# A change to a kernel

A Trainium2 kernel in raw Bass. Each change is traced through the code before it is run; then its result is given, and at the end why.

## The inputs

The reference program's inputs, by name, type and shape:

~~~text
x: float32 [6250, 128]
src: int32 [200000]
dst: int32 [200000]
edge_attr_32: float32 [200000, 32]
L0_gnn_W1: float32 [128, 128]
L0_gnn_b1: float32 [128]
L0_gnn_W2: float32 [128, 128]
L0_gnn_b2: float32 [128]
L1_gnn_W1: float32 [160, 128]
L1_gnn_b1: float32 [128]
L1_gnn_W2: float32 [256, 128]
L1_gnn_b2: float32 [128]
~~~

## The kernel

This version passes the check below. Parts that the changes do not touch are left out, as marked.

~~~python
import itertools
from contextlib import ExitStack
import concourse.bass as bass
from concourse import mybir
F32 = mybir.dt.float32
F32R = mybir.dt.float32r
BF16 = mybir.dt.bfloat16
F16 = mybir.dt.float16
I32 = mybir.dt.int32
ALU = mybir.AluOpType
ACT = mybir.ActivationFunctionType
AX = mybir.AxisListType
P = 128
N = 6250
E = 200000
D = 128
DE = 32
GB = 4
NG = 13
NB = GB * NG
NP = NB * P
GN = GB * P
TC = 4
CE = TC * P
SLOTS = 8
# ... lines 26 to 56 left out
RANGES = 24
RT = 32
DT = RANGES * RT
ROW_WORDS = DE + 2
RANGE_ROWS = P * SB
PERM_ROWS = RANGES * RANGE_ROWS + DT * P
# ... lines 63 to 66 left out
UNIT_TILES = [4, 3] * 7
DU = len(UNIT_TILES)
LO_UNITS = 4
LO_PARTS = -(-DU // LO_UNITS)
LO_BLOCKS = sum(UNIT_TILES[:LO_UNITS])
LO_TURNED_AT = (7, DU + 10)
LO_LOADED_AT = ({DU - 4: (0, 1), DU - 2: (2,), DU: (3,)}, {2 * DU - 1: (0, 1), 2 * DU: (2,), 2 * DU + 1: (3,)})
FIRST_TURN = DT // (SLOTS * TC)
PAIRS = RANGES // 2
PAIR_UNITS = 2 * DU
PAIR_TURNS = 2
PAIR_CHUNKS = PAIR_TURNS * SLOTS
LAST_CHUNKS = (TURNS - FIRST_TURN) * SLOTS - (PAIRS - 1) * PAIR_CHUNKS
MESSAGE_CHUNKS = (PAIRS - 1) * PAIR_CHUNKS + LAST_CHUNKS
PAIR_STEPS = PAIR_UNITS + 2
# ... lines 82 to 87 stand in the diff
SPLITS = [tuple(half_visits[k:k + 2]) for k in range(0, len(half_visits), 2)] + [(k,) for n, k in WHOLE_RUNS for _ in range(n)]
SPLITS += (NW - len(SPLITS)) * [(1, 1)]
VISITS = [sum(k) for k in SPLITS]
KEYS_OF_VISIT = [KEYS // len(SPLITS[w]) for w in range(NW) for _ in range(VISITS[w])]
UNITS = -(-sum(VISITS) // UNIT)
# ... lines 93 to 108 left out
assert NP >= SB * P - 1 + P and TARGETS < SB * P and EP >= E and NCH % SLOTS == 0 and NT % (2 * HT) == 0
assert STRIPS % 2 == 1 and LAST_WIDTH % W == 0 and len(VISITS) == NW and KEYS <= 512 and SB == 12 * SEGS + 1 and STRIP % P == 0
assert SEG % BANKS == 0
assert DT % (SLOTS * TC) == 0 and LAST_CHUNKS % SLOTS == 0 and RANGES % 2 == 0 and DU % 2 == 0 and sum(UNIT_TILES) == SB and RT % 2 == 0
assert DT * P >= RANGE_ROWS
assert RANGES % 2 == 0 and LO_BLOCKS * P * 2 <= RT * ROW_WORDS * 4
assert all((b - a) * SB <= 512 for a, b in TILE_GROUPS) and RT * P < OWN_EDGE and RANGES % RANK_BATCH == 0
assert sum(PACED) + sum(PHASED) == RANGES and P % UNIT == 0
def build(nc, t, out):
    with ExitStack() as ctx:
# ... lines 119 to 135 left out
        ident, iota, partition, spare_row = consts[:, 0:P], consts[:, P:2 * P], consts[:, 2 * P:2 * P + 1], consts[:, 2 * P + 1:kept]
# ... lines 137 to 149 left out
        edge_w = sb("edge_w", [P, TC, D])
        upd_w = sb("upd_w", [P, 2, D])
        bias_row = sb("bias_row", [P, D])
        agg = sb("agg", [P, NP])
        count = sb("count", [P, NB])
        degree = sb("degree", [P, NB])
        dinv = sb("dinv", [P, NB])
        inv_count = sb("inv_count", [P, NB])
        region_a = sb("region_a", [P, SB * STRIP])
        dst_rel = sb("dst_rel", [P, NT])
        with ExitStack() as overlaid:
            def beside(name, shape, dt=F32):
# ... lines 162 to 167 stand in the diff
            a = used[0]
            used[0] += columns
            assert used[0] <= SB * STRIP
            return region_a[:, a:a + columns].bitcast(dt)
        dst_i = carve(NT, I32)
        part_i = carve(NT, I32)
# ... lines 174 to 176 left out
        hot_hi = carve(HT * NB, BF16).rearrange("p (s t n) -> p s t n", s=2, t=HT)
        tile_min = carve(NT, I32)
        tile_max = carve(NT, I32)
        rows_i = carve(CQ * CE, I32)
# ... lines 181 to 186 left out
        h2 = region_a[:, SB * STRIP - NP:SB * STRIP]
        attr = carve(SLOTS * P).rearrange("p (s d) -> p s d", s=SLOTS)
        landed = [carve(SB * ROW_WORDS, I32).rearrange("p (b c) -> p b c", c=ROW_WORDS) for _ in range(2)]
        block_lo_i = carve(SB, I32)
# ... lines 191 to 193 left out
        message_rows = carve(NT - DT, I32)
        x_first = -(-(NP - SB * STRIP // 2) // P) * P
        assert used[0] <= SB * STRIP - NP and 0 < x_first < NP
        parts = region_b[:].bitcast(BF16).rearrange("p (h k d) -> p h k d", h=NB, k=PARTS)
        visit_edges = region_a[:, VB * 2 * P:VB * 4 * P].bitcast(I32).rearrange("p (v k e) -> p v k e", v=VB, k=2)
        node_tiles = region_b[:, 0:SB * P].rearrange("p (b e) -> p b e", b=SB)
        x1 = region_b[:, 0:NB * D].rearrange("p (b d) -> p b d", d=D)
        a = SB * P
        blank = region_b[:, a:a + SB * ROW_WORDS].bitcast(I32)
        a += SB * ROW_WORDS
        block_of_edge = region_b[:, a:a + DT // 2].bitcast(BF16)
        a += DT // 2
        edge_src = region_b[:, a:a + DT].bitcast(I32)
        a += DT
# ... lines 208 to 216 stand in the diff
        region_c = sb("region_c", [P, max(at_key + UNIT * KEYS, NB * D)])
        assert SB * 2 * D + WIDE_SLOTS * WIDE_BLOCKS * 2 * STRIP <= NB * PARTS * D // 2 + max(at_key + UNIT * KEYS, NB * D)
        visit_keys = region_c[:, 0:at_lo].bitcast(F16)
        visit_lo = region_c[:, at_lo:at_src].bitcast(BF16)
        hot_src = region_c[:, at_src:at_key].bitcast(BF16).rearrange("p (k s u) -> p k s u", k=2, u=UNIT)
# ... lines 222 to 232 left out
        messages_of = region_c[:, 0:NB * D].rearrange("p (b d) -> p b d", d=D)
        visit_plan = sb("visit_plan", [P, 2, VB], I32)
        visit_start = sb("visit_start", [P, VB], I32)
        visit_row = sb("visit_row", [P, VB], I32)
        starts = sb("starts", [P, 3, NB])
        starts_i = sb("starts_i", [NB, P], I32)
        ends_i = sb("ends_i", [SB, P], I32)
        per_node = sb("per_node", [SB, P])
        tile_of = sb("tile_of", [P, SB])
        tile_of_i = sb("tile_of_i", [P, SB], I32)
        below = sb("below", [P, SB])
        mixed_i = sb("mixed_i", [1, 1], I32)
        mixed_f = sb("mixed_f", [1, 1])
        chunk_window = sb("chunk_window", [1, 3, NCH], I32)
        row_min = sb("row_min", [P, CQ * TC], I32)
        row_max = sb("row_max", [P, CQ * TC], I32)
        found = sb("found", [P, 4])
        judged = sb("judged", [1, 4])
        flag = sb("flag", [1, 1], I32)
        idx = sb("idx", [P, 2, HALF * TC], I32)
        slot_of_edge = sb("slot_of_edge", [P, DT], I32)
        rows_or_lows = sb("rows_or_lows", [P, max(2 * RT * ROW_WORDS + P * UNIT, SB * P // 2)], I32)
# ... lines 255 to 261 left out
        range_base = sb("range_base", [P, RANGES + 1], I32)
        range_width = sb("range_width", [P, RANGES], I32)
        range_over = sb("range_over", [P, 2, RANGES])
        range_bad = sb("range_bad", [P, 1])
        rows = sb("rows", [P, SLOTS, TC * D])
        onehot = sb("onehot", [P, 2, TC, CW])
        onehot_x = sb("onehot_x", [P, TC, P])
        iota_x = sb("iota_x", [P, P])
# ... lines 270 to 275 stand in the diff
        rstd = sb("rstd", [P, 2, GB])
        eps = sb("eps", [P, 1])
        root = sb("root", [P, NB])
        atleast1 = iota_x[:, 0:NB]
# ... lines 280 to 289 left out
        rest = [onehot_x[:], onehot[:].rearrange("p k t n -> p (k t n)").rearrange("p (b d) -> p b d", d=D)]
        ps_sum = [ps("ps_sum0", [P, 512]), ps("ps_sum1", [P, 512])]
        ps_extra = ps("ps_extra", [P, 512])
# ... lines 293 to 295 left out
        ps_turn = ps("ps_turn", [P, 512])
        ps_node = ps("ps_node", [P, 512])
        ps_feat = ps("ps_feat", [P, 512])
        turn_bank, node_bank, own_bank = [ps_turn, ps_pre[0]], [ps_node, ps_pre[1]], [ps_feat, ps_extra]
        count_banks = [ps_pre[0], ps_pre[1], ps_turn, ps_extra]
# ... lines 301 to 338 left out
        G = {k: sem(f"node_{k}") for k in (
            "stats", "moments", "std", "normed", "turned", "sums", "back", "x1",
            "feat", "products", "tab", "biased", "own_turned", "own", "part", "rest", "h2")}
# ... lines 342 to 356 left out
        def gather_sems(name, every=True, apart=HALF):
            gathered = [sem(f"gathered_{s}_{name}") for s in range(SLOTS // apart)]
            return {"every": every, "apart": apart, "gathered": gathered} | {k: sem(f"{k}_{name}") for k in (
                "idx_a", "idx_b", "onehot", "summed", "added") + every * ("x_onehot", "x_summed", "x_added")}
        full_passes = [gather_sems(f"full_{n}") for n in range(2)]
        msg_pass = gather_sems("msg", True, 1)
        attr_loaded = [sem("attr_loaded_a"), sem("attr_loaded_b")]
        pre_ready = sem("pre_ready")
        rows_added = sem("rows_added")
# ... lines 366 to 372 stand in the diff
        def parts_upto(n, groups):
            return (NG * PARTS + groups) if n else groups * PARTS
        def widened_upto(k, p, engine):
            return k * WIDENED_BY.count(engine) + WIDENED_BY[:p].count(engine)
# ... lines 377 to 388 left out
        def unit_tiles(u):
            first = sum(UNIT_TILES[:u])
            return first, UNIT_TILES[u]
# ... lines 392 to 395 left out
        def mixed_of(engine):
            engine.wait_ge(edges_read, 1)
            return engine.value_load(mixed_i[0:1, 0:1], min_val=0, max_val=1)
# ... lines 399 to 430 left out
        def _(sp):
# ... lines 432 to 473 left out
            def load_attributes(turn, h):
                sp.dma_start(attr[:, h * HALF:(h + 1) * HALF],
                             t["attr_t"][:, bass.ds((turn + FIRST_TURN) * SLOTS + h * HALF, HALF)]).then_inc(attr_loaded[h], 16)
            def load_mixed():
                def load_pair(k, turns, last):
                    for i in range(turns):
                        for h in range(2):
                            sp.wait_ge(rows_added, k * PAIR_CHUNKS + (i * SLOTS + HALF * h + HALF + 2))
                            load_attributes(k * PAIR_TURNS + (i + 1), h)
                            if (i, h) == (1, 0) and not last:
                                sp.wait_ge(B["prepared"], k * 2 + 1)
                                sp.sem_inc(held["sp"], 1)
                                sp.wait_ge(B["staged"], k * PAIR_UNITS + DU)
                                load_blocks(k + 1, 0)
                    if not last:
                        sp.wait_ge(B["prepared"], k * 2 + 2)
                        sp.sem_inc(held["sp"], 1)
                        sp.wait_ge(B["staged"], k * PAIR_UNITS + PAIR_UNITS)
                        load_blocks(k + 1, 1)
                for j in range(2):
                    sp.wait_ge(scattered[j], RANGES // 2 * RT * 16)
# ... lines 495 to 497 left out
            def load_edges(e, messages=False):
# ... lines 499 to 503 left out
                with sp.Fori(0, TURNS) as i:
                    for h in range(2):
                        if messages:
                            sp.wait_ge(e["added"], i * SLOTS + HALF * (h + 1))
# ... lines 508 to 510 left out
                    for h in range(2):
                        for s in range(h * HALF, (h + 1) * HALF, e["apart"]):
                            sp.wait_ge(e["gathered"][s // e["apart"]], (i + 1) * (16 * TC * e["apart"]))
# ... lines 514 to 575 left out
        def _(pool):
            def gather_turn(e, n, i):
                for h in range(2):
                    pool.wait_ge(e["idx_" + "ab"[h]], i * 16 + 16)
                    for k in range(HALF * TC):
                        s, j = h * HALF + k // TC, k % TC
                        if j == 0:
                            pool.wait_ge(e["added"], i * SLOTS + s + 1)
# ... lines 584 to 591 left out
            def gather_messages():
                e = msg_pass
                pool.wait_ge(message_inputs_loaded, 16 * (TC + 1))
                for c in range(MESSAGE_CHUNKS):
                    s = c % SLOTS
                    for j in range(TC):
                        if j == 0:
                            pool.wait_ge(e["added"], c + 1)
# ... lines 600 to 637 left out
            with pool.If(mixed < 1):
                tiles = t["dst_rows"].rearrange("r q (t e) -> (r q t) e", e=P)
                for q, blocks in enumerate(SEARCHES):
                    pool.wait_ge(tiles_found, q + 1)
                    for b in blocks:
                        nc.gpsimd.indirect_dma_start(
                            node_tiles[:, b].bitcast(I32), None, tiles,
                            bass.IndirectOffsetOnAxis(ap=tile_of_i[:, b:b + 1], axis=0)).then_inc(node_tiles_gathered[q // 3], 16)
            pool.wait_ge(starts_moved, 16)
            for b in range(VB):
                nc.gpsimd.indirect_dma_start(
                    visit_start[:, b:b + 1], None, starts_dram,
                    bass.IndirectOffsetOnAxis(ap=visit_plan[:, 0, b:b + 1], axis=0)).then_inc(starts_gathered, 16)
            pool.wait_ge(visit_rows_ready, 1)
            for b in range(VB):
                nc.gpsimd.indirect_dma_start(
                    visit_edges[:, b].rearrange("p k e -> p (k e)"), None, t["edge_rows"],
                    bass.IndirectOffsetOnAxis(ap=visit_row[:, b:b + 1], axis=0)).then_inc(visits_gathered, 16)
            pool.wait_ge(blanked, 16 * (RANGES + 1))
            def full(n):
# ... lines 658 to 660 left out
                if n:
                    pool.wait_ge(G["rest"], NG * PARTS)
                gather(full_passes[n], n)
            ranges = iter(range(RANGES))
            for n in range(3):
# ... lines 666 to 674 left out
                if n == 1:
                    beside = [next(ranges) for _ in range(PACED[1])]
# ... lines 677 to 689 left out
        def _(pe):
            mm = nc.tensor.matmul
# ... lines 692 to 694 left out
            with pe.If(mixed > 0):
# ... lines 696 to 707 left out
                mm(ps_turn[:, 0:NB], above, count[:], start=True, stop=True).then_inc(counted, 1)
                mm(ps_feat[:, 0:NB], ones[:], count[:], start=True, stop=True).then_inc(counted, 1)
            rank_banks = [ps_pre[0], ps_pre[1], ps_turn, ps_feat]
            def sum_ranks(r):
                pe.wait_ge(rank_hot, r + 1)
                for c, (t0, t1) in enumerate(TILE_GROUPS):
# ... lines 714 to 717 left out
                    mm(out_cols, minus_upto[:], tile_first(block_hot[r % 2])[:, t0:t1], start=False, stop=True).then_inc(rank_summed, 1)
# ... lines 719 to 721 left out
            nc.tensor.transpose(ps_sum[0][0:NB, 0:P], starts[:, 0], ident).then_inc(starts_turned, 1)
            for r in range(RANKS_BEFORE_STARTS, RANKS_BEFORE_STARTS + 2):
                sum_ranks(r)
            with pe.If(mixed < 1):
                pe.wait_ge(per_node_ready, 1)
                nc.tensor.transpose(ps_sum[1][:, 0:SB], per_node[:], ident[0:SB, 0:SB]).then_inc(starts_turned, 1)
# ... lines 728 to 733 left out
            def node_phase(n):
# ... lines 735 to 766 left out
                for g in range(NG):
# ... lines 768 to 770 left out
                    if n == 2 and g == FIRST_LOWS_AT[1]:
                        pe.wait_ge(B["prepared"], 1)
                        mm(ps_sum[0][0:SB, 0:P], block_lo[0][:, 0:SB], ident_bf[:], start=True, stop=True).then_inc(B["lo_turned"], 1)
# ... lines 774 to 779 left out
            def sum_chunk(e, i, s, lhs):
# ... lines 781 to 791 left out
                pe.wait_ge(e["added"], c + 7)
# ... lines 793 to 795 left out
                last.then_inc(e["summed"], 1)
            def edge_turn(e, i, messages=False):
                def before(s):
                    if not messages and s % e["apart"] == 0:
                        pe.wait_ge(e["gathered"][s // e["apart"]], (i + 1) * (16 * TC * e["apart"]))
                    if messages:
# ... lines 802 to 804 left out
                        mm(ps_pre[s % 2][:], attr[:, s], edge_w[:].rearrange("p j d -> p (j d)"), start=True, stop=True).then_inc(pre_ready, 1)
# ... lines 806 to 848 left out
            def shared(n):
                pe.wait_ge(G["part"], parts_upto(n, NG))
                if n:
                    pe.wait_ge(G["rest"], NG * PARTS)
# ... lines 853 to 877 left out
            def full(n):
                pe.sem_inc(full_passes[n]["summed"], 2)
# ... lines 880 to 892 left out
            mm(ps_turn[0:1, 0:P], found[:, 0:1], ident, start=True, stop=True).then_inc(flag_ready, 1)
            mm(ps_extra[0:1, 0:1], found[:, 3:4], ones[:, 0:1], start=True, stop=True).then_inc(flag_ready, 1)
            pe.wait_ge(flag_ready, 4)
            flagged = pe.value_load(flag[0:1, 0:1], min_val=0, max_val=1)
# ... lines 897 to 903 left out
            def messages_mixed():
                e = msg_pass
                banks = [ps_node, ps_feat, ps_sum[1]]
                pe.sem_inc(e["summed"], 2)
                pe.sem_inc(B["pre"], 2)
                pe.sem_inc(B["summed"], 2)
                def products_of(k, c):
                    pe.wait_ge(rows_added, k * PAIR_CHUNKS + c + 2)
                    if c % HALF == 0:
                        pe.wait_ge(attr_loaded[c % SLOTS // HALF], (k * PAIR_TURNS + c // SLOTS) * 16 + 16)
                    for q in range(2):
                        for half in range(2):
                            part = slice(half * P // 2, (half + 1) * P // 2)
                            last = mm(pre_halves[:, half, q], attr[part, (c + q) % SLOTS],
                                      edge_w[part, half * 2:half * 2 + 2].rearrange("p j d -> p (j d)"), start=True, stop=True)
                    last.then_inc(pre_ready, 2)
                def sums_of(k, c):
                    pe.wait_ge(msgs_ready, k * PAIR_CHUNKS + c + 1)
                    pe.wait_ge(e["added"], k * PAIR_CHUNKS + c + SLOTS)
                    pe.wait_ge(e["onehot"], k * PAIR_CHUNKS + c + 1)
                    for j in range(TC):
                        last = mm(ps_sum[0][:, 0:CW], rows[:, c % SLOTS, j * D:(j + 1) * D], onehot[:, c % 2, j, 0:CW],
                                  start=(j == 0), stop=(j == TC - 1))
# ... lines 927 to 932 stand in the diff
                    n = unit_tiles(u % DU)[1]
                    pe.wait_ge(B["staged"], k * PAIR_UNITS + u + 1)
                    nc.tensor.transpose(banks[u % 3][0:n * DE, 0:P], unit_attr[u % 2][:, 0:n * DE], ident
                                        ).then_inc(B["turned"], 1)
                def block_products(k, u):
                    b0, n = unit_tiles(u % DU)
                    pe.wait_ge(B["attr"], k * PAIR_UNITS + u + 1)
                    mm(banks[u % 3][:, 0:n * D], attr_turned[u % 2][0:n * DE, :], edge_w[0:n * DE, 0:n].rearrange("p j d -> p (j d)"),
                       start=True, stop=False, skip_group_check=True)
                    pe.wait_ge(B["source"], k * PAIR_UNITS + u + 2)
                    for j in range(n):
                        last = mm(banks[u % 3][:, j * D:(j + 1) * D], source_hot[u % 2][:, j * P:(j + 1) * P], messages_of[:, b0 + j],
                                  start=False, stop=(j == n - 1), skip_group_check=True)
# ... lines 946 to 959 stand in the diff
                        if c is not None and c % 2 == 0 and (not last or c + 2 < chunks):
                            products_of(k, c + 2)
                        if u < PAIR_UNITS:
                            turn_attr(k, u)
                        if c is not None:
# ... lines 965 to 970 stand in the diff
                            turn_lows(k, 1)
                        if u == LO_TURNED_AT[1] and not last:
                            turn_lows(k + 1, 0)
                pe.wait_ge(B["msgs"], 2)
                products_of(0, 0)
# ... lines 976 to 981 stand in the diff
            with pe.If(flagged < 1):
                messages_mixed()
            with pe.If(flagged > 0):
                pe.sem_inc(msg_pass["summed"], 2)
                with pe.Fori(0, TURNS) as i:
                    edge_turn(msg_pass, i, True)
            for g in range(NG):
                pe.wait_ge(fin["free"], max(g, 1))
                for b in range(GB):
                    mm(node_bank[g % 2][:, b * D:(b + 1) * D], h2[:, g * GN + b * P:g * GN + (b + 1) * P], upd_w[:, 0],
                       start=True, stop=True)
                for b in range(GB):
                    last = mm(own_bank[g % 2][:, b * D:(b + 1) * D], agg[:, g * GN + b * P:g * GN + (b + 1) * P], upd_w[:, 1],
# ... lines 995 to 997 left out
        def _(act):
# ... lines 999 to 1002 left out
            with act.If(mixed < 1):
                for b in range(SB):
                    if b:
                        act.wait_ge(searched, b)
                    nc.scalar.activation(searched_out, greatest, ACT.Sign, bias=minus_node[:, b:b + 1],
                                         accum_out=below[:, b:b + 1]).then_inc(searched, 1)
                for q, blocks in enumerate(SEARCHES):
                    act.wait_ge(node_tiles_gathered[q // 3], 16 * (len(blocks) if q == 3 else SEARCHES[2][-1] + 1))
                    for b in blocks:
                        nc.scalar.activation(node_tiles[:, b], node_tiles[:, b].bitcast(I32), ACT.Sign, bias=node_half[:, b:b + 1], scale=-1.0,
# ... lines 1013 to 1015 left out
            def store_lows(k, r, first=False):
# ... lines 1017 to 1019 left out
                nc.scalar.activation(lo_turned, ps_sum[0][0:SB, 0:P] if first else ps_turn[0:SB, 0:P], ACT.Copy).then_inc(B["lo_evicted"], 1)
                act.wait_ge(B["lo_evicted"], k * 2 + r + 2)
                act.dma_start(lo_dram[r].rearrange("(b e) -> b e", e=P), lo_turned).then_inc(B["lo_stored"], 16)
            def node_phase(n):
# ... lines 1024 to 1027 left out
                def features(g):
# ... lines 1029 to 1037 left out
                    if n == 2:
                        nc.scalar.activation(h2[:, g * GN:(g + 1) * GN], turn_bank[g % 2][:], ACT.Relu).then_inc(G["h2"], 1)
# ... lines 1040 to 1137 left out
            act.wait_ge(blanked, 16 * (RANGES + 1))
# ... lines 1139 to 1146 left out
            act.sem_inc(B["lo_evicted"], 1)
            node_phase(2)
            act.wait_ge(G["h2"], NG)
            def messages_mixed():
                banks = [ps_node, ps_feat, ps_sum[1]]
                act.sem_inc(B["msgs"], 2)
# ... lines 1153 to 1161 left out
                def message(k, c):
                    act.wait_ge(rows_added, k * PAIR_CHUNKS + c + 3)
                    nc.scalar.activation(rows[:, c % SLOTS], rows[:, c % SLOTS], ACT.Relu).then_inc(msgs_ready, 1)
                def stage_attr(k, u):
                    b0, n = unit_tiles(u % DU)
                    if u % DU == 0:
                        act.wait_ge(B[f"landed_{u // DU}"], k * 16 + 16)
                    nc.scalar.activation(unit_attr[u % 2][:, 0:n * DE].rearrange("p (b c) -> p b c", c=DE),
                                         landed[u // DU][:, b0:b0 + n, 0:DE].bitcast(F32), ACT.Copy).then_inc(B["staged"], 1)
                def take_attr(k, u):
                    n = unit_tiles(u % DU)[1]
                    act.wait_ge(B["turned"], k * PAIR_UNITS + u + 1)
                    act.wait_ge(B["pre"], k * PAIR_UNITS + u + 1)
                    nc.scalar.activation(attr_turned[u % 2][0:n * DE, :], banks[u % 3][0:n * DE, 0:P], ACT.Copy
                                         ).then_inc(B["attr"], 1)
                def block_message(k, u):
# ... lines 1178 to 1184 stand in the diff
                        if c is not None and (not last or c + 1 < chunks):
                            message(k, c + 1)
                        if u + 1 < PAIR_UNITS:
                            stage_attr(k, u + 1)
                        elif u + 1 == PAIR_UNITS and not last:
                            stage_attr(k + 1, 0)
                        if u < PAIR_UNITS:
                            take_attr(k, u)
                        if 1 <= u <= PAIR_UNITS:
# ... lines 1194 to 1196 left out
                        for i in LO_LOADED_AT[0].get(u, ()):
                            load_lows(k, 1, i, k * PAIR_UNITS + (min(LO_UNITS * (i + 1), DU) + 1))
                        if u == LO_TURNED_AT[1] + 1 and not last:
                            store_lows(k + 1, 0)
                        for i in LO_LOADED_AT[1].get(u, ()):
                            if not last:
                                load_lows(k + 1, 0, i, k * PAIR_UNITS + (DU + min(LO_UNITS * (i + 1), DU) + 1))
                stage_attr(0, 0)
                act.wait_ge(scattered[0], RANGES // 2 * RT * 16)
                load_lows(0, 0, 0)
                act.wait_ge(scattered[1], RANGES // 2 * RT * 16)
                for i in range(1, LO_PARTS):
                    load_lows(0, 0, i)
                message(0, 0)
                with act.Fori(0, PAIRS - 1) as k:
# ... lines 1212 to 1218 stand in the diff
                    for s in range(SLOTS):
                        act.wait_ge(rows_added, i * SLOTS + s + 3)
                        nc.scalar.activation(rows[:, s], rows[:, s], ACT.Relu).then_inc(msgs_ready, 1)
                act.wait_ge(e["added"], SLOTS + NCH)
            with act.If(flagged < 1):
# ... lines 1224 to 1227 left out
        def _(dve):
            v = nc.vector
            steps = [0]
            def link(ins):
                steps[0] += 1
                ins.then_inc(dve_did, 1)
                dve.wait_ge(dve_did, steps[0])
# ... lines 1235 to 1248 left out
            v.tensor_reduce(row_min[0:CR, :], row, AX.X, ALU.min)
            link(v.tensor_reduce(row_max[0:CR, :], row, AX.X, ALU.max))
            dve.drain()
# ... lines 1252 to 1267 left out
            dve.drain()
# ... lines 1269 to 1273 left out
            def take_ranks(r):
                n = len(TILE_GROUPS)
                at = r % RANK_BATCH * RT
                for c, (t0, t1) in enumerate(TILE_GROUPS):
                    dve.wait_ge(rank_summed, r * n + c + 1)
                    v.tensor_reduce(slot_f[0][:, at + t0:at + t1],
                                    [ps_pre[0], ps_pre[1], ps_turn, ps_feat][c][:, 0:(t1 - t0) * SB].rearrange("p (t b) -> p t b", b=SB),
                                    AX.X, ALU.max).then_inc(rank_taken, 1)
# ... lines 1282 to 1336 left out
            with dve.If(mixed > 0):
                v.tensor_single_scalar(part_i, dst_i, P - 1, ALU.bitwise_and)
                dve.drain()
                v.tensor_copy(dst_lo, part_i)
                dve.drain()
                v.tensor_single_scalar(part_i, dst_i, 7, ALU.arith_shift_right)
                dve.drain()
# ... lines 1344 to 1354 left out
                dve.drain()
# ... lines 1356 to 1358 left out
                dve.drain()
                v.tensor_tensor_scan(starts[:, 2], starts[:, 1], starts[:, 1], 0.0, ALU.add, ALU.bypass)
                dve.drain()
                v.tensor_tensor(starts[:, 2], starts[:, 2], starts[:, 1], ALU.subtract)
                dve.drain()
                v.tensor_tensor(starts[:, 0], starts[:, 2], ps_turn[:, 0:NB], ALU.add).then_inc(starts_ready, 1)
                dve.drain()
                hist_steps = steps[0]
                rank_edges(range(RANKS_BEFORE_STARTS))
            with dve.Else():
                steps[0] = hist_steps
                for q, blocks in enumerate(SEARCHES):
# ... lines 1371 to 1373 left out
                    dve.drain()
                    v.tensor_scalar(tile_of[:, at], tile_of[:, at], float(NT - 1), None, ALU.min)
                    dve.drain()
                    v.tensor_copy(tile_of_i[:, at], tile_of[:, at])
                    dve.drain()
# ... lines 1379 to 1382 left out
                dve.drain()
# ... lines 1384 to 1387 left out
            v.tensor_copy(starts_i[:], ps_sum[0][0:NB, 0:P]).then_inc(starts_int, 1)
            rank_edges(range(RANKS_BEFORE_STARTS, RANKS_BEFORE_STARTS + 2))
            with dve.If(mixed < 1):
                dve.wait_ge(starts_int, 1)
                dve.wait_ge(starts_moved, 32)
                v.tensor_tensor(per_node[:], ends_i[:], starts_i[0:SB, :], ALU.subtract).then_inc(per_node_ready, 1)
# ... lines 1394 to 1396 left out
            with dve.If(mixed < 1):
                dve.wait_ge(starts_turned, 2)
                v.tensor_copy(count[:, 0:SB], ps_sum[1][:, 0:SB])
                dve.drain()
# ... lines 1401 to 1435 left out
            def prepare(k, r):
# ... lines 1437 to 1440 left out
                dve.drain()
                v.tensor_copy(block_lo[r][:, 0:SB], block_lo_i)
                dve.drain()
                dve.sem_inc(B["prepared"], 1)
            def node_phase(n):
# ... lines 1446 to 1477 left out
                def rests(g):
                    k = group(n, g)
                    if n:
                        blocks = blocks_of(g)
                        dve.wait_ge(G["part"], parts_upto(n, g + 1))
                        v.tensor_tensor(halves[:, blocks, 1], tab[g % 2][:, 0:blocks.stop - blocks.start], halves[:, blocks, 0].bitcast(F32),
                                        ALU.subtract).then_inc(G["rest"], 1)
                        return
                    for j in range(PARTS - 1):
                        if k:
                            dve.wait_ge(G["part"], (k - 1) * PARTS + j + 2)
                        if j:
                            dve.wait_ge(G["rest"], k * (PARTS - 1) + 1)
                        whole = rest[0] if j else tab[g % 2]
                        v.tensor_tensor(rest[j], whole, upper(whole), ALU.subtract).then_inc(G["rest"], 1)
# ... lines 1493 to 1524 left out
            def edge_turn(e, i, messages=False):
# ... lines 1526 to 1535 left out
                def add(s):
                    c = i * SLOTS + s
                    at = i * SLOTS + s
                    if e["every"]:
                        more = dve.value_load(chunk_window[0:1, 1, bass.ds(at, 1)], min_val=0, max_val=NP // CW)
                        with dve.If(more > 0):
                            a = dve.value_load(chunk_window[0:1, 2, bass.ds(at, 1)], min_val=0, max_val=NCH * (NP // CW))
                            v.tensor_copy(iota_x[:], iota)
                            dve.drain()
                            with dve.Fori(0, more) as k:
                                v.tensor_scalar(iota_x[:], iota_x[:], float(CW), None, ALU.add)
                                dve.drain()
# ... lines 1548 to 1552 left out
                                v.tensor_tensor(w, w, ps_extra[:, 0:CW], ALU.add).then_inc(e["x_added"], 1)
                                dve.drain()
                    dve.wait_ge(e["summed"], c + 3)
                    dve.wait_ge(e["added"], c + SLOTS)
                    w = agg[:, bass.ds(bases[s], CW)]
                    v.tensor_tensor(w, w, ps_sum[s % 2][:, 0:CW], ALU.add).then_inc(e["added"], 1)
# ... lines 1559 to 1567 left out
            def start_pass(e):
                dve.sem_inc(e["added"], SLOTS)
# ... lines 1570 to 1583 left out
            def add_applied(k):
                dve.wait_ge(consumed, k * len(PIECES) + len(pieces_of(k)))
                if k == 0:
                    last, whole = (bass.ds(strip * STRIP, n) for strip, n in zip(APPLIED[0], (LAST_WIDTH, STRIP)))
                    v.tensor_tensor(agg[:, last], agg[:, last], ps_node[:, 0:LAST_WIDTH], ALU.add)
                    v.tensor_tensor(agg[:, whole], agg[:, whole], ps_node[:, STRIP:2 * STRIP], ALU.add).then_inc(strip_added[0], 1)
                    dve.drain()
# ... lines 1591 to 1596 left out
            def add_bank(strip, buf, width):
# ... lines 1598 to 1600 left out
                dve.drain()
            def shared(n):
# ... lines 1603 to 1624 left out
                dve.drain()
            def full(n):
# ... lines 1627 to 1634 left out
                dve.drain()
# ... lines 1636 to 1666 left out
            for b in range(VB):
                dve.wait_ge(visits_turned, b + 1)
                v.tensor_copy(visit_lo[:, b * P:(b + 1) * P], ps_sum[b % 2][:, 0:P])
                v.tensor_scalar(visit_keys[:, b * P:(b + 1) * P], ps_sum[b % 2][:, P:2 * P], 1024.0, -1024.0, ALU.min, ALU.max).then_inc(visits_copied, 1)
# ... lines 1671 to 1683 left out
            dve.drain()
            dve.sem_inc(G["sums"], 1)
            dve.sem_inc(dense_done, 2)
            dve.wait_ge(x_loaded, 48)
            node_phase(2)
            dve.wait_ge(G["tab"], 3 * NG)
# ... lines 1690 to 1695 stand in the diff
                def hot(k, c):
                    v.tensor_tensor(onehot[:, c % 2, :, 0:CW], iota[:, None, 0:CW].to_broadcast([P, TC, CW]),
                                    dst_rel[:, bass.ds((k * PAIR_CHUNKS + (FIRST_TURN * SLOTS + c)) * TC, TC)
                                            ].unsqueeze(2).to_broadcast([P, TC, CW]), ALU.is_equal).then_inc(e["onehot"], 1)
                def add(k, c, base):
                    dve.wait_ge(e["summed"], k * PAIR_CHUNKS + c + 3)
# ... lines 1702 to 1714 stand in the diff
                    i = u % DU // LO_UNITS
                    dve.wait_ge(B[f"lo_loaded_{i % 2}"], (k * 2 + u // DU) * 32 + (i // 2 * 16 + 16))
                    dve.wait_ge(B["pre"], k * PAIR_UNITS + u + 1)
                    v.tensor_scalar(source_hot[u % 2][:, 0:n], lows, partition, None, ALU.is_equal).then_inc(B["source"], 1)
# ... lines 1719 to 1725 stand in the diff
                    dve.wait_ge(pre_ready, k * PAIR_CHUNKS + (c // 2 * 2 + 2))
                    dve.wait_ge(e["gathered"][c % SLOTS], (k * PAIR_TURNS + c // SLOTS + 1) * (16 * TC))
# ... lines 1728 to 1740 stand in the diff
                            target(k, u - 1)
                        if c is not None:
                            if c % SLOTS == 0:
                                _, bases = nc.values_load_multi_w_load_instructions(
# ... lines 1745 to 1751 stand in the diff
                            prepare(k, 1)
# ... lines 1753 to 1765 stand in the diff
                messages_mixed()
            with dve.If(flagged > 0):
                start_pass(msg_pass)
                with dve.Fori(0, TURNS) as i:
                    edge_turn(msg_pass, i, True)
                dve.wait_ge(msg_pass["added"], NCH + SLOTS)
# ... lines 1772 to 1788 left out
def kernel(**inputs):
# ... lines 1790 to 1793 left out
    x = np.zeros((NP, D), np.float32)
# ... lines 1795 to 1812 left out
    constants = np.concatenate([np.eye(P), np.tile(np.arange(P), (P, 1)), np.arange(P)[:, None],
                                RANGES * RANGE_ROWS + np.arange(P * RT).reshape(P, RT), np.tile(np.arange(KEYS), (P, 1)),
# ... lines 1815 to 1834 left out
~~~

## The check

Each version is built for the chip and then run in the instruction-level simulator with its race detector on. The run must end, and the outputs must be finite and agree with the reference within bounds. A version can fail by a data race, a semaphore race, a deadlock, NaN or inf, wrong values, a read of memory that it has not written, or a refusal by the build. The simulator fills memory that was never written with NaN and refuses most reads of bytes that still belong to an earlier tile.

## Change 1, to the kernel above

~~~diff
--- before.py
+++ after.py
@@ -82,6 +82,7 @@
 PREPARED_AT = (5, DU + 8)
 PACED = (16, 6)
 PHASED = (1, 1, 0)
+TURNED_SUMS_AT = 2
 FIRST_LOWS_AT = (4, 7, 9)
 KEYS = W * SB
 half_visits = list(FIRST_HALVES) + [k for n, k in HALF_RUNS for _ in range(n)]
@@ -162,6 +163,10 @@
                 return overlaid.enter_context(nc.sbuf_tensor(name, shape, dt))
             halves = beside("table_halves", [P, SB, 2, D], F32R)
             wide = beside("wide_counts", [P, WIDE_SLOTS, WIDE_BLOCKS, 2, STRIP], F32R)
+        with ExitStack() as overlaid:
+            beside("x1_place", [P, NB * D])
+            msg_parts = beside("msg_parts", [P, 2, TC, 2, D], F32R)
+            target_hot = beside("target_hot", [P, 2, TC, P], F32R)
         region_b = sb("region_b", [P, NB * PARTS * D // 2])
         used = [0]
         def carve(columns, dt=F32):
@@ -208,9 +213,6 @@
         slot_f = [region_b[:, a + j * RANK_BATCH * RT:a + (j + 1) * RANK_BATCH * RT] for j in range(3)]
         assert a + 3 * RANK_BATCH * RT <= NB * PARTS * D // 2
         a = NB * D
-        source_hot = [region_b[:, a + j * 512:a + (j + 1) * 512] for j in range(2)]
-        target_hot = [region_b[:, a + (2 + j) * 512:a + (3 + j) * 512] for j in range(2)]
-        block_msgs = [region_b[:, a + (4 + j) * 512:a + (5 + j) * 512] for j in range(2)]
         attr_turned = [region_b[:, a + 6 * 512 + j * P:a + 6 * 512 + (j + 1) * P] for j in range(2)]
         assert a + 6 * 512 + 2 * P <= NB * PARTS * D // 2
         at_lo, at_src, at_key = VB * P // 2, VB * P, VB * P + P * UNIT
@@ -270,6 +272,9 @@
         iota_key = sb("iota_key", [P, KEYS, SIDE], F16)
         iota_units = sb("iota_units", [P, P, UNIT], BF16)
         zero_bf = sb("zero_bf", [P, P], BF16)
+        source_hot = [iota_units[:].rearrange("p n u -> p (n u)").bitcast(F32), slot_of_edge[:, 0:512].bitcast(F32)]
+        range_sums = onehot_x[:, 0]
+        base_before = below[0:1, 0:RANGES + 1].bitcast(I32)
         stats = sb("stats", [P, GB, 6])
         moments = sb("moments", [P, 2, GB, 2])
         std = sb("std", [P, 2, GB])
@@ -366,7 +371,7 @@
         msgs_ready = sem("msgs_ready")
         B = {k: sem(f"block_{k}") for k in ("landed_0", "landed_1", "staged", "prepared", "turned", "lo_turned", "lo_evicted", "lo_stored", "lo_loaded_0",
                                             "lo_loaded_1", "attr", "source", "pre",
-                                            "msgs", "target", "summed", "added")}
+                                            "msgs", "rest", "target", "summed", "folded", "sums_turned", "added")}
         fin = {k: sem(f"fin_{k}") for k in ("multiplied", "free", "out", "stored_0", "stored_1", "steps")}
         block = ctx.enter_context(nc.Block())
         N_LOADS = 9
@@ -927,6 +932,7 @@
                     last.then_inc(e["summed"], 1)
                 def turn_lows(k, r):
                     pe.wait_ge(B["prepared"], k * 2 + r + 1)
+                    pe.wait_ge(B["added"], k * 2 + r + 1)
                     pe.wait_ge(B["lo_evicted"], k * 2 + r + 1)
                     mm(ps_turn[0:SB, 0:P], block_lo[r][:, 0:SB], ident_bf[:], start=True, stop=True).then_inc(B["lo_turned"], 1)
                 def turn_attr(k, u):
@@ -946,14 +952,20 @@
                     last.then_inc(B["pre"], 1)
                 def block_sums(k, u):
                     n = unit_tiles(u % DU)[1]
-                    pe.wait_ge(B["msgs"], k * PAIR_UNITS + u + 3)
+                    pe.wait_ge(B["rest"], k * PAIR_UNITS + u + 1)
                     pe.wait_ge(B["target"], k * PAIR_UNITS + u + 1)
                     if u % DU == 0:
-                        pe.wait_ge(B["added"], k * 2 + u // DU + 1)
+                        pe.wait_ge(B["folded"], k * 2 + u // DU + 1)
                     for j in range(n):
-                        last = mm(ps_extra[:, 0:P], block_msgs[u % 2][:, j * D:(j + 1) * D], target_hot[u % 2][:, j * P:(j + 1) * P],
+                        last = mm(ps_extra[:, 0:2 * D], target_hot[:, u % 2, j], msg_parts[:, u % 2, j].rearrange("p h d -> p (h d)"),
                                   start=(u % DU == 0 and j == 0), stop=(u % DU == DU - 1 and j == n - 1))
                     last.then_inc(B["summed"], 1)
+                def turn_sums(k, before, lows_next=True):
+                    pe.wait_ge(B["folded"], k * 2 + before + 1)
+                    pe.wait_ge(B["added"], k * 2 + before + 1)
+                    if lows_next:
+                        pe.wait_ge(B["lo_evicted"], k * 2 + before + 2)
+                    nc.tensor.transpose(ps_turn[:, 0:P], range_sums, ident).then_inc(B["sums_turned"], 1)
                 def pair_of(k, chunks, last):
                     for u in range(PAIR_STEPS):
                         c = chunk_of(u, chunks)
@@ -965,6 +977,10 @@
                             sums_of(k, c)
                         if 1 <= u <= PAIR_UNITS:
                             block_products(k, u - 1)
+                        if u == TURNED_SUMS_AT:
+                            turn_sums(k, 0)
+                        if u == DU + TURNED_SUMS_AT:
+                            turn_sums(k, 1)
                         if 2 <= u:
                             block_sums(k, u - 2)
                         if u == LO_TURNED_AT[0]:
@@ -976,6 +992,7 @@
                 with pe.Fori(0, PAIRS - 1) as k:
                     pair_of(k, PAIR_CHUNKS, False)
                 pair_of(PAIRS - 1, LAST_CHUNKS, True)
+                turn_sums(PAIRS, 0, False)
             node_phase(2)
             pe.wait_ge(B["lo_evicted"], 2)
             pe.wait_ge(message_inputs_loaded, 16 * (TC + 1))
@@ -1178,7 +1195,8 @@
                     n = unit_tiles(u % DU)[1]
                     act.wait_ge(B["pre"], k * PAIR_UNITS + u + 3)
                     act.wait_ge(B["summed"], k * PAIR_UNITS + u + 1)
-                    nc.scalar.activation(block_msgs[u % 2][:, 0:n * D], banks[u % 3][:, 0:n * D], ACT.Relu).then_inc(B["msgs"], 1)
+                    nc.scalar.activation(msg_parts[:, u % 2, 0:n, 0], banks[u % 3][:, 0:n * D].rearrange("p (j d) -> p j d", d=D), ACT.Relu
+                                         ).then_inc(B["msgs"], 1)
                 def pair_of(k, chunks, last):
                     for u in range(PAIR_STEPS):
                         c = chunk_of(u, chunks)
@@ -1212,7 +1230,7 @@
                     pair_of(k, PAIR_CHUNKS, False)
                 pair_of(PAIRS - 1, LAST_CHUNKS, True)
                 act.wait_ge(msg_pass["added"], SLOTS + MESSAGE_CHUNKS)
-                act.wait_ge(B["added"], RANGES + 1)
+                act.wait_ge(B["added"], RANGES + 2)
             def messages_full():
                 e = msg_pass
                 with act.Fori(0, TURNS) as i:
@@ -1690,6 +1708,10 @@
             dve.wait_ge(agg_cleared, NG)
             def messages_mixed():
                 e = msg_pass
+                banks = [ps_node, ps_feat, ps_sum[1]]
+                v.memset(base_before[:, 0:1], 0)
+                link(v.tensor_copy(base_before[:, 1:], range_base[0:1, 0:RANGES]))
+                v.memset(range_sums, 0.0).then_inc(B["folded"], 1)
                 dve.sem_inc(e["added"], SLOTS)
                 dve.sem_inc(B["source"], 1)
                 dve.sem_inc(B["added"], 1)
@@ -1702,13 +1724,23 @@
                     dve.wait_ge(e["added"], k * PAIR_CHUNKS + c + SLOTS)
                     w = agg[:, bass.ds(base, CW)]
                     v.tensor_tensor(w, w, ps_sum[0][:, 0:CW], ALU.add).then_inc(e["added"], 1)
-                def add_range(k, r, chunks_added):
-                    base = dve.value_load(range_base[0:1, bass.ds(k * 2 + r, 1)], min_val=0, max_val=NP - P)
+                def fold(k, r):
                     dve.wait_ge(B["summed"], k * PAIR_UNITS + ((r + 1) * DU + 2))
-                    dve.wait_ge(e["added"], k * PAIR_CHUNKS + (SLOTS + chunks_added))
+                    dve.wait_ge(B["sums_turned"], k * 2 + r + 1)
+                    v.tensor_reduce(range_sums, ps_extra[:, 0:2 * D].rearrange("p (h d) -> p d h", h=2), AX.X, ALU.add).then_inc(B["folded"], 1)
+                def add_range(k, before):
+                    base = dve.value_load(base_before[0:1, bass.ds(k * 2 + before, 1)], min_val=0, max_val=NP - P)
+                    dve.drain()
+                    dve.wait_ge(B["sums_turned"], k * 2 + before + 1)
                     w = agg[:, bass.ds(base, P)]
-                    v.tensor_tensor(w, w, ps_extra[:, 0:P], ALU.add).then_inc(B["added"], 1)
+                    v.tensor_tensor(w, w, ps_turn[:, 0:P], ALU.add).then_inc(B["added"], 1)
                     dve.drain()
+                def rest_of(k, u):
+                    n = unit_tiles(u % DU)[1]
+                    dve.wait_ge(B["msgs"], k * PAIR_UNITS + u + 3)
+                    v.scalar_tensor_tensor(out=msg_parts[:, u % 2, 0:n, 1], in0=banks[u % 3][:, 0:n * D].rearrange("p (j d) -> p j d", d=D),
+                                           scalar=0.0, in1=msg_parts[:, u % 2, 0:n, 0].bitcast(F32), op0=ALU.max, op1=ALU.subtract
+                                           ).then_inc(B["rest"], 1)
                 def source(k, u):
                     first, n = (a * P for a in unit_tiles(u % DU))
                     lows = spread_lo[:, first:first + n]
@@ -1719,7 +1751,7 @@
                 def target(k, u):
                     b0, n = unit_tiles(u % DU)
                     dve.wait_ge(B["summed"], k * PAIR_UNITS + u + 1)
-                    v.tensor_tensor(target_hot[u % 2][:, 0:n * P].rearrange("p (j n) -> p j n", n=P),
+                    v.tensor_tensor(target_hot[:, u % 2, 0:n],
                                     iota[:, None, :].to_broadcast([P, n, P]),
                                     block_dst[u // DU][:, b0:b0 + n].unsqueeze(2).to_broadcast([P, n, P]), ALU.is_equal).then_inc(B["target"], 1)
                 def products_in(k, c):
@@ -1728,13 +1760,18 @@
                     halves = rows[:, c % SLOTS].rearrange("p (k c) -> p k c", k=2)
                     v.tensor_tensor(halves, halves, pre_halves[:, :, c % 2], ALU.add).then_inc(rows_added, 1)
                 def pair_of(k, chunks, last):
-                    added = 0
                     for u in range(PAIR_STEPS):
                         c = chunk_of(u, chunks)
                         if u == DU + 2:
-                            add_range(k, 0, added)
+                            fold(k, 0)
                         if u < PAIR_UNITS:
                             source(k, u)
+                        if 2 <= u:
+                            rest_of(k, u - 2)
+                        if u == TURNED_SUMS_AT + 1:
+                            add_range(k, 0)
+                        if u == DU + TURNED_SUMS_AT + 1:
+                            add_range(k, 1)
                         if c is not None and (not last or c + 1 < chunks):
                             hot(k, c + 1)
                         if 1 <= u <= PAIR_UNITS:
@@ -1745,7 +1782,6 @@
                                     chunk_window[0:1, 0, bass.ds(k * PAIR_CHUNKS + (FIRST_TURN * SLOTS + c), SLOTS)],
                                     engines=[mybir.EngineType.DVE], min_val=0, max_val=NP - P)
                             add(k, c, bases[c % SLOTS])
-                            added = c + 1
                             if not last or c + 2 < chunks:
                                 products_in(k, c + 2)
                         if u == PREPARED_AT[0]:
@@ -1753,13 +1789,14 @@
                         if u == PREPARED_AT[1] and not last:
                             dve.wait_ge(B["target"], k * PAIR_UNITS + DU)
                             prepare(k + 1, 0)
-                    add_range(k, 1, added)
+                    fold(k, 1)
                 hot(0, 0)
                 products_in(0, 0)
                 products_in(0, 1)
                 with dve.Fori(0, PAIRS - 1) as k:
                     pair_of(k, PAIR_CHUNKS, False)
                 pair_of(PAIRS - 1, LAST_CHUNKS, True)
+                add_range(PAIRS, 0)
                 dve.wait_ge(e["added"], MESSAGE_CHUNKS + SLOTS)
             dve.sem_inc(rows_added, 2)
             with dve.If(flagged < 1):
~~~

### Trace

1. Hunks in order.
- `TURNED_SUMS_AT = 2`, a step number.
- A second `overlaid` stack: `x1_place`, `msg_parts`, `target_hot` (F32R), under the later `region_b`.
- Three old names leave `region_b`.
- `source_hot` moves to `iota_units` and `slot_of_edge`; `range_sums` is `onehot_x[:, 0]`; `base_before` is a view of `below`.
- Semaphores `rest`, `folded`, `sums_turned` appear.
- PE: `turn_lows` waits `added`; `block_sums` swaps operands and fills `ps_extra[:, 0:256]`; `turn_sums` transposes into `ps_turn`.
- ACT: Relu goes to `msg_parts[..., 0]`; the last wait becomes `RANGES + 2`.
- DVE: initial memsets, `fold`, a delayed `add_range`, `rest_of`, a new `target` shape, a trailing `add_range(PAIRS, 0)`.

2. Placement. `NB*D` = 52*128 = 6656 words. `msg_parts` takes 2*4*2*128 = 2048 words, `target_hot` 2*4*128 = 1024. They end at word 9728, which is `a + 6 * 512`, where `attr_turned` starts. The three removed names covered exactly these 3072 words. `beside` reads `overlaid` when called, so the second stack is used, and it closes before `region_b` is made. If the allocator hands freed addresses out again, as the first overlay needs, `x1` and `attr_turned` are not overlapped.

3. Borrowed buffers. `source_hot[0]` needs 512 fp32, so `P * UNIT` bf16 must be at least 1024, that is `UNIT >= 8`; the value of `UNIT` is left out. `slot_of_edge` has `DT` = 24*32 = 768 columns, so `0:512` fits. `below` has `SB` = 49 columns against 25. `onehot_x[:, 0]` has 128. `base_before` gets column 0 from the memset and columns 1 to 24 from the copy, so all 25 are written. `range_sums` is zeroed before `folded` reaches 1.

4. Can DVE write `slot_of_edge` while odd scatters still take indices from it? The first such write is `source(0, 1)`, at step 1. It waits `lo_loaded_0 >= 16`, whose load follows only `scattered[0]` on ACT. A second route: `add(0, 0)` waits `summed >= 3`, PE's `sums_of(0, 0)` waits `msgs_ready >= 1`, and ACT's `message(0, 0)` stands after `act.wait_ge(scattered[1], ...)`. If `chunk_of(0)` is 0, that add comes before `source(0, 1)`, which closes the order. `chunk_of` is left out. The gather waited on by `products_in(0, 0)` is also issued by Pool; whether that wait covers the odd scatters is left open here. This stays as a residual risk.

5. Operands. `rest_of` has one PSUM input (`banks[u % 3]`) and one SBUF input, within the Trainium skill's PSUM limit of one PSUM tensor input for VectorE. Its output is `[P, n, 128]` with two free dimensions. Matmul: stationary `target_hot` F32R [128, 128], moving 256 columns F32R, output 256 fp32, half a bank. `out[node, (h d)]` sums the target one-hot times each message part, as intended. ACT writes the rounded Relu, and DVE subtracts its F32 view from `max(x, 0)`, so the two parts sum to the message. `fold` adds h, and the transpose restores feature-by-node for `agg`.

6. Start of the counts. `folded` is 1 from the memset, `added` 1 from `sem_inc`, `summed` 2. `lo_evicted` is 1 from `sem_inc`, and the first low store adds one, giving 2. PE step 2 `turn_sums(0, 0)`: folded 1, added 1, lo_evicted 2; it transposes zeros and `sums_turned` = 1. DVE step 3 `add_range(0, 0)` adds zeros at base 0; `added` = 2. PE step 7 `turn_lows(0, 1)` needs added 2; ACT step 8 makes lo_evicted 3. DVE step 16 `fold(0, 0)` needs summed 16, met by 2 plus units 0 to 13, the last in PE step 15; `folded` = 2. PE step 16 `turn_sums(0, 1)` needs 2, 2, 3. DVE step 17 makes `added` 3. PE step 24 `turn_lows(1, 0)` needs added 3.

7. Middle and end. `fold(0, 1)` needs summed 30 and sums_turned 2; `folded` = 3. `turn_sums(1, 0)` needs 3, 3 and lo_evicted 4, given by the store after step 24. At k = 11, `turn_sums(11, 1)` needs lo_evicted 25: 1 + 1 + 12 + 11 = 25. The final `turn_sums(12, 0, False)` needs folded 25 = 1 + 24 and added 25 = 1 + 24. `add_range(12, 0)` needs sums_turned 25, reads `base_before[24]`, which is `range_base[23]`, and makes `added` 26. ACT waits `RANGES + 2` = 26.

8. Cycle check by step. DVE step u: `source(u)` needs `block_products(u-2)` from PE step u-1. `rest_of(u-2)` needs ACT's `block_message(u-2)` from step u-1, which needs those products and `block_sums(u-4)`. `target(u-1)` needs `block_sums(u-3)` from PE step u-1. PE's `block_sums(u-2)` needs `rest_of(u-2)` of DVE step u and `target(u-2)` of step u-1. At step 16 `fold` stands before `rest_of(14)` and needs only PE step 15. `turn_sums` stands before `block_sums` and needs only that fold. Nothing points forward.

9. Does a new PSUM read meet a writer? `banks[u % 3]` is read by ACT, then by DVE after `msgs`. PE's next writer is `turn_attr(u + 3)`, one step after `block_sums(u)`, which waited on `rest`. Across pairs, unit 27 and the next unit 0 both use bank 0; `block_sums(k, 27)` comes before `turn_attr(k+1, 0)` on PE. In `ps_turn`, each `turn_lows` waits for `added` and each `turn_sums` for `lo_evicted`, so the DVE and ACT reads finish before overwriting. In `ps_extra`, a new group waits for `folded`. The node phase's ACT reads of `ps_turn` precede `attr` = 1, which PE takes in `block_products(0, 0)` before `turn_sums`.

10. SBUF reuse. `block_message(u+2)` waits summed u+3, hence `block_sums(u)`, which followed `rest_of(u)`; both halves of the slot are free. `range_sums` is rewritten only after `sums_turned`. The removed wait on `e["added"]` guarded `agg`; `dve.drain()` now stands before the update, and another after it, so neighbouring adds are finished. The loads from `base_before` come after `link`, and after waits on PE work that needed later DVE results.

11. Does `link` inside the If upset later counts? It raises `steps` once, and a run with `flagged < 1` makes the matching increment. The other branch would differ only if later code used `link`; the tail is left out.

12. The counts agree to the end, and the operands and bank handovers hold. The riskiest new access is the `slot_of_edge` write in `source(0, 1)`. The forecast is a pass, with a data race there as the main alternative and an undersized `iota_units` after it.

Verdict before the run: it passes the check (chance of passing: 77 in 100).

### Result

The version passed the check.

## Why change 1 passed

A near version deadlocked:

~~~text
DeadlockException: Deadlock detected!
simulate(): machine quiescent with 7 timeline(s) still parked — deadlock:
  The program has branches, so an instruction said to be still to come may never run.
  Core 0: PE is stuck at I-21118 (Matmult, kernel.py:967): block_lo_evicted (Sem230) is 25 and must be >= 26. Everything found on this core that adds to it has run; ACT I-25783 (Activation, kernel.py:1036) is the last in program order.
[cut]
~~~

From that version to this one:

~~~diff
--- before.py
+++ after.py
@@ -961,8 +961,9 @@
                                   start=(u % DU == 0 and j == 0), stop=(u % DU == DU - 1 and j == n - 1))
                     last.then_inc(B["summed"], 1)
-                def turn_sums(k, before):
+                def turn_sums(k, before, lows_next=True):
                     pe.wait_ge(B["folded"], k * 2 + before + 1)
                     pe.wait_ge(B["added"], k * 2 + before + 1)
-                    pe.wait_ge(B["lo_evicted"], k * 2 + before + 2)
+                    if lows_next:
+                        pe.wait_ge(B["lo_evicted"], k * 2 + before + 2)
                     nc.tensor.transpose(ps_turn[:, 0:P], range_sums, ident).then_inc(B["sums_turned"], 1)
                 def pair_of(k, chunks, last):
@@ -992,5 +993,5 @@
                     pair_of(k, PAIR_CHUNKS, False)
                 pair_of(PAIRS - 1, LAST_CHUNKS, True)
-                turn_sums(PAIRS, 0)
+                turn_sums(PAIRS, 0, False)
             node_phase(2)
             pe.wait_ge(B["lo_evicted"], 2)
@@ -1730,6 +1731,6 @@
                 def add_range(k, before):
                     base = dve.value_load(base_before[0:1, bass.ds(k * 2 + before, 1)], min_val=0, max_val=NP - P)
+                    dve.drain()
                     dve.wait_ge(B["sums_turned"], k * 2 + before + 1)
-                    dve.drain()
                     w = agg[:, bass.ds(base, P)]
                     v.tensor_tensor(w, w, ps_turn[:, 0:P], ALU.add).then_inc(B["added"], 1)
~~~

The place where the near version broke is the extra transpose after the last pair, now `turn_sums(PAIRS, 0, False)`. `turn_sums` shares `ps_turn` with the low turns, so inside the pairs it waits `k * 2 + before + 2` on `B["lo_evicted"]`.

That count starts at 1 from `act.sem_inc(B["lo_evicted"], 1)`. The 24 low evictions, one per range, bring it to 25. The last pair turns no low for a next pair, as `if u == LO_TURNED_AT[1] and not last:` shows.

At `PAIRS` = 12 the unconditional wait asks for 12*2 + 0 + 2 = 26. The near version's message says this: PE stuck, `block_lo_evicted` "is 25 and must be >= 26", everything found on that core that adds to it already run. `if lows_next:` and the `False` argument remove that wait.

Dropping it leaves `ps_turn` guarded. `turn_sums(11, 1)`, earlier on PE, already waited 11*2 + 1 + 2 = 25, the last eviction. The final call still waits `folded` 25 and `added` 25, so the last sums are in `range_sums` and the previous `add_range` has read the bank.

The deciding rule, that a wait needs enough increments, comes from the code and the message.

The trace in hindsight. Step 7 decided it: its counts reach 25 for `lo_evicted`, `folded` and `added`, and the final call asks no more. It did not say why omitting the low wait leaves `ps_turn` safe.

Step 8 is false in "needs only that fold": `turn_sums` also waits for `added` and, inside the pairs, for `lo_evicted`; step 6 places both at earlier steps, so its conclusion stands.

Step 9 is false in "each `turn_sums` for `lo_evicted`": the final `turn_sums(PAIRS, 0, False)` does not; the value 25 was already awaited in `turn_sums(11, 1)`.

Steps 3 (`UNIT`), 4 (`chunk_of`), 6 (the ACT store at step 8) and 11 (the tail) rested on left-out lines. The pass settles for the simulator that `iota_units` is large enough and that no race was reported on `slot_of_edge`; it does not show which line orders that write, nor the chip's behaviour, not run.

To carry over. When a step is delayed by one turn and so gains a trailing call after the loop, recount each wait in that call against the total increments, and for any wait it drops find the earlier wait that already covers the shared bank.
